# A change to a kernel

A Trainium2 kernel in raw Bass. Each change is traced through the code before it is run; then its result is given, and at the end why.

## The inputs

From the reference program:

~~~python
kernel_name = 'mk_adaln_d2_jaxref_r8_5e7a4c'
~~~

The reference program's inputs, by name, type and shape:

~~~text
L0_attn_x: float32 [8, 512, 128]
L0_attn_Wq: float32 [128, 1024]
L0_attn_Wk: float32 [128, 256]
L0_attn_Wv: float32 [128, 256]
L0_attn_Wo: float32 [1024, 128]
L0_ffn_w_gate: float32 [352, 128]
L0_ffn_w_up: float32 [352, 128]
L0_ffn_w_down: float32 [128, 352]
L0_c: float32 [8, 128]
L0_wmod: float32 [128, 768]
L1_attn_Wq: float32 [128, 128]
L1_attn_bq: float32 [128]
L1_attn_Wk: float32 [128, 128]
L1_attn_bk: float32 [128]
L1_attn_Wv: float32 [128, 128]
L1_attn_bv: float32 [128]
L1_attn_Wo: float32 [128, 128]
L1_attn_bo: float32 [128]
L1_attn_rel_bias_table: float32 [32, 16]
L1_attn_grep_W: float32 [8, 8]
L1_attn_grep_b: float32 [8]
L1_attn_grep_a: float32 [1, 16, 1, 1]
L1_ffn_w_gate: float32 [352, 128]
L1_ffn_w_up: float32 [352, 128]
L1_ffn_w_down: float32 [128, 352]
L1_c: float32 [8, 128]
L1_wmod: float32 [128, 768]
~~~

## The kernel

This version passes the check below. Parts that the changes do not touch are left out, as marked.

~~~python
from contextlib import ExitStack
import numpy as np
import concourse.bass as bass
from concourse import mybir
F32 = mybir.dt.float32
BF16 = mybir.dt.bfloat16
FP16 = mybir.dt.float16
I32 = mybir.dt.int32
ALU = mybir.AluOpType
ACT = mybir.ActivationFunctionType
X = mybir.AxisListType.X
B, L, D = 8, 512, 128
QT = L // 128
TILES = B * QT
H0, KV0, DH0 = 16, 4, 64
G0 = H0 // KV0
PAIRS = H0 // 2
LN_EPS = 1e-5
SHIFT = 1024.0
WSCALE = 1024.0
NR = 4
def modulation(nc, ctx, sb, c, wmod, out_t, out_bc, ident, tag):
    with ExitStack() as ex:
        def tsb(name, shape, dt=F32):
            return ex.enter_context(nc.sbuf_tensor(f"{tag}_{name}", shape, dt))
        def psb(name, shape, dt=F32):
            return ex.enter_context(nc.psum_tensor(f"{tag}_{name}", shape, dt))
# ... lines 28 to 37 left out
        pT = psb("pT", [D, 512])
        pM = psb("pM", [128, 2, 512])
# ... lines 40 to 47 left out
        def _(act):
            act.wait_ge(loaded, 32)
            nc.scalar.activation(e_sb[:], c_sb[:], ACT.Exp, scale=-1.0).then_inc(exped, 1)
# ... lines 51 to 69 left out
        def _(dve):
# ... lines 71 to 78 left out
            nc.vector.tensor_tensor(s_sb[:], c_sb[:], e_sb[:], ALU.mult).then_inc(silu_ok, 1)
# ... lines 80 to 87 left out
            for g in (0, 3):
                link(nc.vector.tensor_scalar(sgn[:], out_bc[:, :, g, :], 0.0, 2.0, ALU.is_ge, ALU.mult))
# ... lines 90 to 92 left out
                link(nc.vector.scalar_tensor_tensor(out=out_bc[:, :, g, :], in0=sgn[:], scalar=-1.0,
                                                    in1=mag[:], op0=ALU.add, op1=ALU.mult))
FIRST, LAST = -7, 66
LOOP_FROM, PERIOD, ROUNDS = 3, 16, 3
def pipeline():
    steps = {}
    for s in range(FIRST, LAST + 1):
        def pair(p):
            return 0 <= p < B * PAIRS
        def seq(off):
            b, r = divmod(s - off, 8)
# ... lines 104 to 134 stand in the diff
            slots[7].append(("LN", b, 2))
        if (b := seq(-6)) is not None:
            slots[4].append(("HT", b))
# ... lines 138 to 151 stand in the diff
    steps = pipeline()
    job, rope = {}, {}
    for s in range(FIRST, LAST + 1):
        for it in steps[s]:
            if it[0] in ("A", "K", "B", "M", "O", "V", "HT", "W"):
                job[it] = len(job)
            if it[0] in ("RS", "KS"):
                rope[it[1:]] = len(rope)
    ropes_in_order = list(rope)
    JOBS16 = job[("O", LOOP_FROM - 2 + PERIOD)] - job[("O", LOOP_FROM - 2)]
    ROPE16 = rope[(LOOP_FROM + 3 + PERIOD,)] - rope[(LOOP_FROM + 3,)]
    assert JOBS16 % 2 == 0 and ROPE16 % 2 == 0
    with ExitStack() as ex:
        def sb(name, shape, dt=F32):
            return ex.enter_context(nc.sbuf_tensor(f"a0_{name}", shape, dt))
        def psb(name, shape, dt=F32):
            return ex.enter_context(nc.psum_tensor(f"a0_{name}", shape, dt))
        def sem(name):
            return ex.enter_context(nc.semaphore(f"a0_{name}"))
        wq_hi = sb("wq_hi", [D, 2, H0 * DH0], FP16)
        wq_lo = sb("wq_lo", [D, 2, H0 * DH0], FP16)
        wk_hi = sb("wk_hi", [D, 2, KV0 * DH0], FP16)
        wk_lo = sb("wk_lo", [D, 2, KV0 * DH0], FP16)
# ... lines 175 to 182 stand in the diff
        stats = sb("stats", [128, QT, 6])
        mv = sb("mv", [128, QT, 2])
        veps = sb("veps", [128, QT])
        rstd = sb("rstd", [128, QT])
        xhat = sb("xhat", [128, QT, D])
# ... lines 188 to 195 stand in the diff
        qq = sb("qq", [128, 4, 2, 2, L], FP16)
        q_hl, q_hm = qq[:, :, 0, :, :], qq[0:DH0 + 1, :, 1, :, :]
        kk = sb("kk", [128, 2, KV0, 3, L], FP16)
        k_l1 = sb("k_l1", [DH0 + 1, 2, KV0, L], FP16)
        v_hi = sb("v_hi", [128, 2, QT, KV0, 66], FP16)
        v_lo = sb("v_lo", [128, 2, QT, KV0, DH0], FP16)
        nmx = sb("nmx", [128, 2, 8])
        nmx16 = sb("nmx16", [128, 2, 8], FP16)
        nmT = sb("nmT", [8, 2, 128], FP16)
        probs = sb("probs", [128, 2, QT, 2, L])
        wq = probs[:, 0, 0, :, :].rearrange("p h l -> p (h l)")
        wk = probs[:, 0, 1, 0, 0:KV0 * DH0]
        wv = probs[:, 0, 1, 0, KV0 * DH0:2 * KV0 * DH0]
        p_lo = sb("p_lo", [128, 2, QT, 2, L], FP16)
        rsum = sb("rsum", [128, 2, QT])
# ... lines 211 to 219 stand in the diff
        free = [sem("free0"), sem("free1")]
        ln_stat, ln_agg, ln_eps, ln_rstd, ln_done = (sem(n) for n in ("lnst", "lnag", "lnep", "lnrs", "lnx"))
        ht_done, v_hi_done, v_done = sem("ht"), sem("vhi"), sem("vd")
        rope_mul, rope_sum, rope_hi, rope_lo = sem("rmul"), sem("rsum"), sem("rhi"), sem("rlo")
        q_sent = [sem(f"qsent{k}") for k in range(4)]
        k_sent = [sem("ksent0"), sem("ksent1")]
        mx_done, mx16_done, mT_done = sem("mx"), sem("mx16"), sem("mT")
        m_sent = [sem("msent0"), sem("msent1")]
        s_done, exp_done, lo_pool, lo_dve = sem("sdone"), sem("edone"), sem("lop"), sem("lod")
# ... lines 229 to 237 stand in the diff
            def wait(self, s, value, per_turn):
                if self.i is not None:
                    self.eng.wait_ge(s, self.i * per_turn + value)
                elif value > 0:
                    self.eng.wait_ge(s, value)
            def pairs(self, s, count, per_pair):
                self.wait(s, count * per_pair, PERIOD * per_pair)
            def seqs(self, s, count, per_seq):
                self.wait(s, count * per_seq, 2 * per_seq)
            def jobs(self, s2, n, more):
                self.wait(s2[n % 2], n // 2 + more, JOBS16 // 2)
            def earlier(self, n, m):
                if n % 2 != m % 2:
                    self.jobs(free, m, 1)
            def ropes(self, s, count, per):
                self.wait(s, count * per, ROPE16 * per)
            def q_rows(self, p):
                self.wait(q_sent[p % 4], (p // 4 + 1) * 64, PERIOD // 4 * 64)
            def k_rows(self, b, m):
                self.wait(k_sent[m], (b + 1) * 96, 2 * 96)
            def rows_of(self, r):
                if r >= 0:
                    key = ropes_in_order[r]
                    (self.q_rows if len(key) == 1 else self.k_rows)(*key)
            def seq_index(self, b):
                return b if self.i is None else self.i * 2 + b
        def run(eng, item):
# ... lines 265 to 267 left out
            with eng.Fori(0, ROUNDS) as i:
                t = Turn(eng, i)
                for s in range(LOOP_FROM, LOOP_FROM + PERIOD):
                    for it in steps[s]:
                        item(t, it)
            for s in range(LOOP_FROM + PERIOD * ROUNDS, LAST + 1):
                for it in steps[s]:
                    item(Turn(eng, None), it)
        def x_tile(t, b, qt):
            if t.i is None:
                return x_sb[:, QT * b + qt, :]
            return x_sb[:, bass.ds(t.i * (2 * QT) + (QT * b + qt), 1), :].rearrange("p a d -> p (a d)")
        def x_seq(t, b):
            if t.i is None:
                return x_sb[:, QT * b:QT * (b + 1), :]
            return x_sb[:, bass.ds(t.i * (2 * QT) + QT * b, QT), :]
        @block.sync
# ... lines 285 to 291 stand in the diff
                if kind == "RL":
                    p, r, sl = it[1], rope[it[1:]], it[1] % 4
                    t.ropes(rope_lo, r + 1, 1)
                    for h in range(2):
                        rows = slice(DH0 * h, DH0 * (h + 1))
                        sp.dma_start(qq[0:DH0, sl, :, h, :], rhi[rows, r % NR:r % NR + 1, :].to_broadcast([DH0, 2, L])
                                     ).then_inc(q_sent[p % 4], 16)
                        sp.dma_start(qq[DH0:128, sl, 0, h, :], rlo[rows, r % NR, :]).then_inc(q_sent[p % 4], 16)
                elif kind == "KL":
                    b, m = it[1:]
                    r, par = rope[it[1:]], it[1] % 2
                    t.ropes(rope_lo, r + 1, 1)
                    for h in range(2):
                        rows, g = slice(DH0 * h, DH0 * (h + 1)), 2 * m + h
                        hi = rhi[rows, r % NR:r % NR + 1, :].to_broadcast([DH0, 2, L])
                        sp.dma_start(kk[0:DH0, par, g, 0:2, :], hi).then_inc(k_sent[m], 16)
                        sp.dma_start(kk[DH0:128, par, g, 0:3:2, :], hi).then_inc(k_sent[m], 16)
                        sp.dma_start(k_l1[0:DH0, par, g, :], rlo[rows, r % NR, :]).then_inc(k_sent[m], 16)
                elif kind == "M":
                    p = it[1]
                    t.jobs(free, job[it], 1)
                    sp.dma_start(qq[DH0:DH0 + 1, p % 4, 1, :, :].rearrange("o h (a c) -> o (h a) c", c=128),
                                 nmT[:, p % 2, :]).then_inc(m_sent[p % 2], 16)
            run(sp, item)
        @block.tensor
        def _(pe):
            pe.wait_ge(loaded, 96)
            pe.wait_ge(ready, 7)
            pe.wait_ge(swapped, 1)
# ... lines 321 to 327 stand in the diff
                    b = it[1]
# ... lines 329 to 397 stand in the diff
                        hi = probs[:, p % 2, kt, h, :].bitcast(BF16)[:, qt * 256 + 1:(qt + 1) * 256:2]
                        lo = p_lo[:, p % 2, kt, h, qt * 128:(qt + 1) * 128]
                        nc.tensor.matmul(out, hi, v_hi[:, b % 2, kt, g, 0:65], start=(kt == 0), stop=False)
                        nc.tensor.matmul(out[:, 0:DH0], hi, v_lo[:, b % 2, kt, g, :], start=False, stop=False)
                        last = nc.tensor.matmul(out, lo, v_hi[:, b % 2, kt, g, 0:65], start=False, stop=(kt == QT - 1))
                    if qt == QT - 1:
                        last.then_inc(o_done, 1)
                elif kind == "O":
                    p = it[1]
                    t.pairs(on_done, p + 1, 2)
                    for qt in range(QT):
                        last = nc.tensor.transpose(bank[:, qt * 128:(qt + 1) * 128], o_n[:, p % 2, qt, :], ident[:])
                elif kind == "W":
                    b = it[1]
                    t.earlier(n, job[("O", PAIRS * b + PAIRS - 1)])
                    for qt in range(QT):
                        for j in range(PAIRS):
                            last = nc.tensor.matmul(bank[:, qt * D:(qt + 1) * D], oT[:, j, qt * 128:(qt + 1) * 128],
                                                    wo[:, j, :], start=(j == 0), stop=(j == PAIRS - 1))
                if n is not None:
                    last.then_inc(full[n % 2], 1)
            run(pe, item)
        @block.scalar
        def _(act):
            act.wait_ge(loaded, 96)
            nc.scalar.activation(ident16[:], ident[:], ACT.Copy).then_inc(ready, 1)
            for whole, hi in ((wq, wq_hi[:, 0, :]), (wk, wk_hi[:, 0, :]), (wv, wv_hi[:])):
                nc.scalar.activation(hi, whole, ACT.Copy, scale=WSCALE).then_inc(w_hi_done, 1)
            def item(t, it):
# ... lines 427 to 433 stand in the diff
                    bi = t.seq_index(b)
                    col = (lambda k: modT[:, k, b:b + 1]) if t.i is None else (lambda k: modT[:, k, bass.ds(bi, 1)])
                    t.seqs(ht_done, b, 1)
# ... lines 437 to 452 stand in the diff
                    t.ropes(rope_sum, r + 1, 1)
                    t.rows_of(r - NR)
# ... lines 455 to 461 stand in the diff
                                         scale=1.0 / SHIFT).then_inc(mx16_done, 1)
                elif kind == "M":
                    p = it[1]
                    t.wait(m_sent[p % 2], p // 2 * 16, PERIOD // 2 * 16)
                    nc.scalar.activation(nmT[:, p % 2, :], bank[0:8, 0:64].bitcast(FP16),
                                         ACT.Copy).then_inc(free[n % 2], 1)
                elif kind == "O":
                    p = it[1]
                    b, j = divmod(p, PAIRS)
                    nc.scalar.activation(oT[:, j, :], bank, ACT.Copy).then_inc(free[n % 2], 1)
            run(act, item)
        @block.vector
        def _(dve):
            n_link = [0]
            nc.vector.memset(k_l1[DH0:DH0 + 1, :, :, :], SHIFT).then_inc(ready, 1)
            nc.vector.memset(v_hi[:, :, :, :, DH0:DH0 + 1], 1.0).then_inc(ready, 1)
            nc.vector.memset(kk[DH0:128, :, :, 1, :], 0.0).then_inc(ready, 1)
            nc.vector.memset(kk[0:DH0, :, :, 2, :], 0.0).then_inc(ready, 1)
            dve.wait_ge(loaded, 96)
            dve.wait_ge(w_hi_done, 3)
            for whole, hi, lo in ((wq, wq_hi[:, 0, :], wq_lo[:, 0, :]), (wk, wk_hi[:, 0, :], wk_lo[:, 0, :]),
                                  (wv, wv_hi[:], wv_lo[:])):
                nc.vector.scalar_tensor_tensor(out=lo, in0=whole, scalar=WSCALE, in1=hi, op0=ALU.mult,
                                               op1=ALU.subtract)
            nc.vector.drain()
            for w, heads in ((wq_hi, H0), (wq_lo, H0), (wk_hi, KV0), (wk_lo, KV0)):
# ... lines 488 to 491 left out
            def item(t, it):
                kind = it[0]
                n = job.get(it)
                if kind == "LN" and it[2] == 0:
                    b = it[1]
                    for qt in range(QT):
                        last = nc.vector.bn_stats(stats[:, qt, :], x_tile(t, b, qt))
                    nc.vector.drain()
                    for qt in range(QT):
                        last = nc.vector.bn_aggr(mv[:, qt, :], stats[:, qt, :])
                    last.then_inc(ln_agg, 1)
                elif kind == "LN" and it[2] == 2:
                    b = it[1]
                    t.seqs(ln_rstd, b + 1, 1)
                    if b >= 1:
                        t.jobs(full, job[("HT", b - 1)], 1)
                    for qt in range(QT):
# ... lines 509 to 541 stand in the diff
                elif kind == "D" and it[3] == QT - 1:
                    p, h, _ = it[1:]
                    t.wait(o_done, 2 * p + h + 1, 2 * PERIOD)
                    out = ps_o[:, h, 0:QT * 65].rearrange("p (a c) -> p a c", c=65)
                    nc.vector.reciprocal(rsum[:, h, :], out[:, :, DH0]).then_inc(o_rec, 1)
                    t.wait(o_rec, 2 * p + h + 1, 2 * PERIOD)
                    nc.vector.tensor_tensor(o_n[:, p % 2, :, h * DH0:(h + 1) * DH0], out[:, :, 0:DH0],
                                            rsum[:, h, :].unsqueeze(2).to_broadcast([128, QT, DH0]),
                                            ALU.mult).then_inc(on_done, 1)
                elif kind == "W":
                    b = it[1]
# ... lines 553 to 559 stand in the diff
        def _(pool):
            nc.gpsimd.memset(eps[:], LN_EPS).then_inc(ready, 1)
            nc.gpsimd.memset(half[:], -0.5).then_inc(ready, 1)
            pool.wait_ge(ready, 7)
            def item(t, it):
                kind = it[0]
                if kind == "LN" and it[2] == 1:
                    b = it[1]
                    t.seqs(ln_agg, b + 1, 1)
                    nc.gpsimd.tensor_tensor(veps[:], mv[:, :, 1], eps[:], ALU.add).then_inc(ln_eps, 1)
                    t.seqs(ln_eps, b + 1, 1)
                    nc.gpsimd.tensor_tensor(rstd[:], veps[:], half[:], ALU.pow).then_inc(ln_rstd, 1)
# ... lines 572 to 580 stand in the diff
                    t.ropes(rope_hi, r + 1, 1)
                    nc.gpsimd.tensor_tensor(rlo[:, r % NR, :], rot[:, r % 2, :], rhi[:, r % NR, :],
                                            ALU.subtract).then_inc(rope_lo, 1)
                elif kind == "HL":
                    b = it[1]
# ... lines 586 to 594 stand in the diff
                elif kind == "W":
                    b = it[1]
                    t.jobs(free, job[it], 1)
                    nc.gpsimd.tensor_tensor(x_seq(t, b), x_seq(t, b), yg[:], ALU.add).then_inc(x_done, 1)
            run(pool, item)
BLK = 16
INNER = 352
KB, NB = D // BLK, INNER // BLK
# ... lines 603 to 609 left out
def fp4_scales(eng, x, amax, scale, rinv):
    eng.tensor_reduce(amax, x, axis=X, op=ALU.max, apply_absolute_value=True)
    eng.drain()
    eng.tensor_scalar(scale, amax, 1.0 / 6.0, TINY, ALU.mult, ALU.max)
# ... lines 614 to 616 left out
    eng.tensor_scalar(rinv, amax, TIE_DOWN, None, ALU.mult)
    eng.drain()
def ffn_weights(nc, ex, ident, dram, tag, w_gu, w_dn):
    with ExitStack() as e2:
# ... lines 621 to 630 left out
        def _(sp):
            sp.wait_ge(zeroed, 1)
            for a, name in ((0, "w_gate"), (1, "w_up")):
                sp.dma_start(wf[:, 3 * a * D:(3 * a + 2) * D].rearrange("p (t k) -> p t k", k=D),
                             dram[name][0:256, :].rearrange("(t p) k -> p t k", p=128)).then_inc(loaded, 16)
                sp.dma_start(wf[0:96, (3 * a + 2) * D:(3 * a + 3) * D],
                             dram[name][256:INNER, :]).then_inc(loaded, 16)
            sp.dma_start(wf[:, 6 * D:], dram["w_down"]).then_inc(loaded, 16)
        @block.vector
        def _(dve):
# ... lines 641 to 644 left out
            nc.vector.tensor_tensor(wr[:], w[:], sc[:, 2, :].unsqueeze(2).to_broadcast([128, n, BLK]), ALU.mult)
# ... lines 646 to 648 left out
            nc.vector.tensor_scalar(wm[:], wm[:], MAGIC, MAGIC, ALU.mult, ALU.max)
# ... lines 650 to 652 left out
            nc.vector.tensor_tensor(wr[:], wr[:], wm[:], ALU.subtract)
            nc.vector.drain()
            nc.vector.tensor_tensor(w[:], wr[:], sc[:, 1, :].unsqueeze(2).to_broadcast([128, n, BLK]),
                                    ALU.mult).then_inc(quantized, 1)
        @block.tensor
        def _(pe):
            pe.wait_ge(quantized, 1)
            for a in range(2):
                for k, (k0, rows) in enumerate(K_TILES):
                    src = wf[0:rows, (3 * a + k) * D:(3 * a + k + 1) * D]
                    nc.tensor.transpose(pt[:, a, k0:k0 + rows], src, ident[0:rows, 0:rows])
            for k, (k0, rows) in enumerate(K_TILES):
# ... lines 665 to 668 left out
        def _(act):
# ... lines 670 to 672 left out
            for k, (k0, rows) in enumerate(K_TILES):
                nc.scalar.activation(w_dn[0:rows, k, :], pt[0:rows, 2, k * D:(k + 1) * D], ACT.Copy)
def ffn(nc, x_sb, mod_bc, ident, dram, tag):
    with ExitStack() as ex:
        def sb(name, shape, dt=F32):
            return ex.enter_context(nc.sbuf_tensor(f"{tag}_{name}", shape, dt))
        def psb(name, shape):
            return ex.enter_context(nc.psum_tensor(f"{tag}_{name}", shape, F32))
# ... lines 681 to 684 left out
        ffn_weights(nc, ex, ident, dram, tag, w_gu, w_dn)
# ... lines 686 to 706 left out
        yg = sb("yg", [128, QT, D])
        ps_h = psb("ps_h", [D, QT * 128])
        ps_gu = psb("ps_gu", [128, 2, 2, 512])
        ps_t = psb("ps_t", [128, 2, 512])
        ps_y = psb("ps_y", [128, QT, D])
# ... lines 712 to 720 left out
        def _(pe):
# ... lines 722 to 731 left out
            def turn(g, half):
# ... lines 733 to 735 left out
                for t in range(2):
                    n0 = (2 * half + t) * INNER
                    for k, (k0, rows) in enumerate(K_TILES):
# ... lines 739 to 742 left out
            def down(g, half):
# ... lines 744 to 746 left out
                for t in range(2):
                    for k, (k0, rows) in enumerate(K_TILES):
# ... lines 749 to 802 left out
        def _(dve):
            def hidden(g, half):
                dve.wait_ge(sig_ok, 2 * g + half + 1)
                part = h2[:, 2 * half:2 * half + 2, :]
                nc.vector.tensor_tensor(part, sig[:], ps_gu[:, :, 0, 0:INNER], ALU.mult)
                nc.vector.drain()
                nc.vector.tensor_tensor(part, part, ps_gu[:, :, 1, 0:INNER], ALU.mult).then_inc(gu_read, 1)
            def scaled(x, r, s, n):
                nc.vector.tensor_reduce(s[:, 0, :], x, axis=X, op=ALU.max, apply_absolute_value=True)
                nc.vector.drain()
                nc.vector.tensor_scalar(s[:, 1, :], s[:, 0, :], -1.0 / 6.0, -TINY, ALU.mult, ALU.min)
# ... lines 814 to 816 left out
                nc.vector.tensor_scalar(s[:, 2, :], s[:, 0, :], -TIE_DOWN, None, ALU.mult)
                nc.vector.drain()
                return nc.vector.tensor_tensor(r[:], x, s[:, 2, :].unsqueeze(2).to_broadcast([128, n, BLK]), ALU.mult)
            def negated_round(r, c):
# ... lines 821 to 824 left out
                return nc.vector.scalar_tensor_tensor(out=rf, in0=cf, scalar=LIFT, in1=rf, op0=ALU.add,
                                                      op1=ALU.subtract)
            for i in STEPS:
                if has(i):
                    hidden(i, 0)
                if has(i + 1):
                    g = i + 1
                    dve.wait_ge(xhat_ok, QT * (g + 1))
                    nc.vector.tensor_tensor(h[:], xhat[:], mod_bc[:, g:g + 1, 2, :].to_broadcast([128, QT, D]), ALU.mult)
# ... lines 834 to 857 left out
                if has(i - 1):
# ... lines 859 to 861 left out
                    nc.vector.tensor_tensor(yg[:], ps_y[:], mod_bc[:, g:g + 1, 3, :].to_broadcast([128, QT, D]),
                                            ALU.mult).then_inc(y_read, 1)
                    nc.vector.drain()
                    nc.vector.tensor_tensor(x, x, yg[:], ALU.add)
# ... lines 866 to 869 left out
        def _(pool):
# ... lines 871 to 874 left out
            for i in STEPS:
                if has(i - 1):
# ... lines 877 to 880 left out
                    nc.gpsimd.tensor_tensor(q2[:], r2[:], s2[:, 1, :].unsqueeze(2).to_broadcast([128, QT * NB, BLK]),
                                            ALU.mult).then_inc(q2_ok, 1)
                if has(i + 1):
# ... lines 884 to 887 left out
                    nc.gpsimd.tensor_tensor(q1[:], r1[:], s1[:, 1, :].unsqueeze(2).to_broadcast([128, QT * KB, BLK]),
                                            ALU.mult).then_inc(q1_ok, 1)
                if has(i + 2):
# ... lines 891 to 893 left out
                    nc.gpsimd.tensor_tensor(negm[:], consts[:, 2, :], mv[:, :, 0], ALU.subtract)
# ... lines 895 to 899 left out
                    nc.gpsimd.tensor_tensor(shift[:], negm[:], rstd[:], ALU.mult).then_inc(rstd_ok, 1)
# ... lines 901 to 905 left out
def layer1_weights(nc, ex, mod_bc, ident, dram, tag, w_all, b_hl, wo_g, bo_hl, bias, grep_a):
    with ExitStack() as e2:
# ... lines 908 to 925 left out
        loaded, masked, turned, biased, b_hi_ok, lo_ok, moved = (
            e2.enter_context(nc.semaphore(f"{tag}_{n}"))
            for n in ("loaded", "masked", "turned", "biased", "bhi", "lo", "moved"))
# ... lines 929 to 932 left out
        def _(sp):
            loads = [(w[:, k, :], dram[n]) for k, n in enumerate(("wq", "wk", "wv", "wo"))]
            loads += [(mask[:], dram["mask"]), (bq[:], dram["bq"].rearrange("(p o) -> p o", o=1)),
                      (gb[:], dram["gb"].rearrange("(o n) -> o n", o=1)),
                      (table[:].rearrange("p n h -> p (n h)"),
                       dram["table"].rearrange("(o n) h -> o (n h)", o=1).to_broadcast([128, NBUCK * H1])),
# ... lines 939 to 961 left out
        def _(dve):
# ... lines 963 to 981 left out
            nc.vector.tensor_tensor(bo_lo[:], bo_g[:], bo_hl[0:1, :], ALU.subtract).then_inc(lo_ok, 1)
# ... lines 983 to 998 left out
def layer1_attention(nc, x_sb, modT, mod_bc, ident, dram):
    tag = "a1"
    with ExitStack() as ex:
        def sb(name, shape, dt=F32):
            return ex.enter_context(nc.sbuf_tensor(f"{tag}_{name}", shape, dt))
        def psb(name, shape):
            return ex.enter_context(nc.psum_tensor(f"{tag}_{name}", shape, F32))
# ... lines 1006 to 1046 left out
        free = [sem("free0"), sem("free1")]
# ... lines 1048 to 1050 left out
        job = {}
# ... lines 1052 to 1070 left out
        def wait_full(eng, *key):
            n = job[key]
            eng.wait_ge(full[n % 2], n // 2 + 1)
        def wait_free(eng, *key):
            n = job[key]
            if n >= 2:
                eng.wait_ge(free[n % 2], n // 2)
# ... lines 1078 to 1082 left out
        def _(pe):
            pe.wait_ge(ready, 1)
            def turn_in(r):
                pe.wait_ge(xhat_ok, B * (r + 1))
                for half in range(2):
# ... lines 1088 to 1091 left out
                    last.then_inc(full[job["HT", r, half] % 2], 1)
            def project(r, b):
# ... lines 1094 to 1098 left out
                nc.tensor.matmul(out, ones[:], b_hl[:, cols], start=False,
                                 stop=True).then_inc(full[job["KVG", r, b] % 2], 1)
            for r in range(-1, QT + 1):
# ... lines 1102 to 1105 left out
                if has(r - 1):
                    pe.wait_ge(on_ok, r)
                    for half in range(2):
# ... lines 1109 to 1112 left out
                        last.then_inc(full[job["OT", r - 1, half] % 2], 1)
# ... lines 1114 to 1116 left out
                if has(r - 1):
                    for half in range(2):
                        wait_free(pe, "Y", r - 1, half)
                        bank = bank_of("Y", r - 1, half)
                        turned_out = job["OT", r - 1, half]
                        pe.wait_ge(free[turned_out % 2], turned_out // 2 + 1)
# ... lines 1123 to 1127 left out
                        last.then_inc(full[job["Y", r - 1, half] % 2], 1)
# ... lines 1129 to 1148 left out
        def _(act):
# ... lines 1150 to 1157 left out
            def modulate(r):
                if r >= 1:
                    act.wait_ge(q_ok, r)
                for half in range(2):
# ... lines 1162 to 1168 left out
                    last.then_inc(free[job["HT", r, half] % 2], 1)
            def keep(r, b):
# ... lines 1171 to 1175 left out
                nc.scalar.activation(qkvg[:, r % 2, b, cols], bank_of("KVG", r, b)[:, 0:cols.stop - cols.start],
                                     ACT.Copy).then_inc(free[job["KVG", r, b] % 2], 1)
            for r in range(-1, QT + 1):
# ... lines 1179 to 1183 left out
                if has(r - 1):
                    if r >= 2:
                        wait_full(act, "Y", r - 2, 1)
                    for half in range(2):
                        wait_full(act, "OT", r - 1, half)
                        nc.scalar.activation(oT[:, half * HB:(half + 1) * HB, :].rearrange("p b n -> p (b n)"),
                                             bank_of("OT", r - 1, half), ACT.Copy
                                             ).then_inc(free[job["OT", r - 1, half] % 2], 1)
# ... lines 1192 to 1199 left out
                if has(r):
# ... lines 1201 to 1204 left out
                    nc.scalar.activation(ps_p[:], score[:, 0:HB, :, :], ACT.Exp).then_inc(prob_ok, 1)
                    nc.scalar.activation(prob[:], score[:, HB:B, :, :], ACT.Exp).then_inc(prob_ok, 1)
        @block.gpsimd
        def _(pool):
# ... lines 1209 to 1212 left out
            def spread(r):
# ... lines 1214 to 1221 left out
                nc.gpsimd.tensor_tensor(shift[:, r % 2, :], negm[:], rstd[:, r % 2, :], ALU.mult).then_inc(rstd_ok, 1)
# ... lines 1223 to 1225 left out
            for r in range(QT):
# ... lines 1227 to 1229 left out
                for t in range(HB, B):
                    nc.gpsimd.tensor_tensor(s_prod[:, t, :, :],
                                            qkvg[:, r % 2, t:t + 1, 0:D].to_broadcast([128, B, D]),
                                            qkvg[:, r % 2, :, D:2 * D], ALU.mult).then_inc(s_mul_pool, 1)
                pool.wait_ge(gate_ok, r + 1)
                nc.gpsimd.tensor_tensor(gbias[:], gate[:].unsqueeze(2).to_broadcast([128, B, B, H1]), bias[:],
                                        ALU.mult).then_inc(gbias_ok, 1)
# ... lines 1237 to 1239 left out
                for t in range(HB, B):
                    if r >= 1:
                        pool.wait_ge(p_sum, B * r)
                    nc.gpsimd.tensor_tensor(p_prod[:, t, :, :].rearrange("p s (h d) -> p s h d", d=DH1),
                                            prob[:, t - HB, :, :].unsqueeze(3).to_broadcast([128, B, H1, DH1]),
                                            qkvg[:, r % 2, :, 2 * D:3 * D].rearrange("p s (h d) -> p s h d", d=DH1),
                                            ALU.mult).then_inc(p_mul_pool, 1)
        @block.vector
        def _(dve):
# ... lines 1249 to 1258 left out
            def score_sum(t, per, n):
                s, value = (s_mul_dve, per * HB + t + 1) if t < HB else (s_mul_pool, per * HB + t - HB + 1)
                dve.wait_ge(s, value)
                nc.vector.tensor_reduce(score[:, t, :, :].rearrange("p s h -> p (s h)"),
                                        s_prod[:, t, :, :].rearrange("p s (h d) -> p (s h) d", d=DH1),
                                        axis=X, op=ALU.add).then_inc(s_sum, 1)
            def normalise_out(r):
# ... lines 1266 to 1268 left out
                nc.vector.tensor_tensor(o_n[:].rearrange("p t (h d) -> p t h d", d=DH1),
                                        ps_o[:].rearrange("p t (h d) -> p t h d", d=DH1),
                                        rden[:].unsqueeze(3).to_broadcast([128, B, H1, DH1]),
                                        ALU.mult).then_inc(on_ok, 1)
            def residual(r):
                for half in range(2):
                    wait_full(dve, "Y", r, half)
                    x = x_tiles(r, half * HB, (half + 1) * HB)
                    nc.vector.tensor_tensor(x, bank_of("Y", r, half).rearrange("p (b d) -> p b d", d=D), x,
                                            ALU.add).then_inc(free[job["Y", r, half] % 2], 1)
            statistics(0)
            statistics(1)
            for r in range(QT):
# ... lines 1282 to 1293 left out
                for k in range(HB):
                    nc.vector.tensor_tensor(s_prod[:, k, :, :], ps_q[:, k:k + 1, :].to_broadcast([128, B, D]),
                                            qkvg[:, r % 2, :, D:2 * D], ALU.mult).then_inc(s_mul_dve, 1)
# ... lines 1297 to 1313 left out
                nc.vector.tensor_tensor(score[:], score[:], mx[:].unsqueeze(2).to_broadcast([128, B, B, H1]),
                                        ALU.subtract).then_inc(score_ok, 1)
# ... lines 1316 to 1318 left out
                for k in range(HB):
                    if r >= 1:
                        dve.wait_ge(p_sum, B * (r - 1) + 2 * k + 1)
                    nc.vector.tensor_tensor(p_prod[:, k, :, :].rearrange("p s (h d) -> p s h d", d=DH1),
                                            ps_p[:, k, :, :].unsqueeze(3).to_broadcast([128, B, H1, DH1]),
                                            qkvg[:, r % 2, :, 2 * D:3 * D].rearrange("p s (h d) -> p s h d", d=DH1),
                                            ALU.mult).then_inc(p_mul_dve, 1)
# ... lines 1326 to 1334 left out
        def sb(name, shape, dt=F32):
            return ex.enter_context(nc.sbuf_tensor(name, shape, dt))
# ... lines 1337 to 1372 left out
def tables():
# ... lines 1374 to 1376 left out
    cos = np.tile(np.cos(emb).T, (2, 1)).astype(np.float32) / np.float32(WSCALE)
    sin = np.sin(emb).T.astype(np.float32) / np.float32(WSCALE)
    sin[:DH0 // 2] *= -1
    sin = np.tile(sin, (2, 1))
# ... lines 1381 to 1395 left out
~~~

## The check

Each version is built for the chip and then run in the instruction-level simulator with its race detector on. The run must end, and the outputs must be finite and agree with the reference within bounds. A version can fail by a data race, a semaphore race, a deadlock, NaN or inf, wrong values, a read of memory that it has not written, or a refusal by the build. The simulator fills memory that was never written with NaN and refuses most reads of bytes that still belong to an earlier tile. The race detector takes semaphore waits and drains, with what follows from them, as order. Queue order serves between TensorE's matmuls and transposes, except in the row-tile case below; on another engine it does not order a compute instruction's write after an earlier compute instruction's read, whatever the distance. It also counts as data races, when nothing orders them, two engines on one PSUM bank and 32-partition quadrant, reads included; two matmuls from different row tiles of one tiling mode into one bank and quadrant; and two Pool instructions in which different Q7 cores both read or both write the same 16 partitions, the cores being counted from each operand's start partition. A wait on an engine's compute instruction covers its earlier compute instructions. Most reads of SBUF or PSUM bytes last written under another tensor's name are refused, padding included.

## Change 1, to the kernel above

~~~diff
--- before.py
+++ after.py
@@ -104,31 +104,32 @@
             return b if r == 0 and 0 <= b < B else None
         slots = [[] for _ in range(8)]
         if pair(s):
-            for kt in range(QT):
-                slots[2 * kt].append(("C", s, kt))
+            for i in range(8):
+                slots[i].append(("C", s, i))
         if (b := seq(10)) is not None:
             slots[0].append(("W", b))
-        if pair(s + 1):
-            slots[0].append(("MX", s + 1))
-        if pair(s - 2):
-            slots[2].append(("O", s - 2))
+        if pair(s + 2):
+            for i in range(4):
+                slots[2 * i].append(("B", s + 2, i))
         if pair(s + 3):
-            slots[1].append(("A", s + 3, 0))
-            slots[2].append(("A", s + 3, 1))
+            slots[1].append(("A", s + 3))
             slots[3].append(("RS", s + 3))
             slots[4].append(("RH", s + 3))
-            slots[5].append(("RL", s + 3))
+            slots[7].append(("RL", s + 3))
         if pair(s + 1):
-            slots[3].append(("M", s + 1))
-        if pair(s + 2):
-            for i in range(8):
-                slots[i].append(("B", s + 2, i))
+            slots[2].append(("MX", s + 1))
+            slots[4].append(("M", s + 1))
+        if pair(s - 2):
+            slots[3].append(("O", s - 2))
         if pair(s - 1):
-            for n, k in enumerate((2, 3, 4, 5, 6, 6, 7, 7)):
-                slots[k].append(("D", s - 1, n // 4, n % 4))
+            slots[0].append(("L", s - 1, 7))
+            for n, k in enumerate((0, 1, 2, 3, 4, 5)):
+                slots[k].append(("D", s - 1, (n + 2) // 4, (n + 2) % 4))
         if pair(s):
-            for n, k in enumerate((1, 1, 3, 3, 5, 5, 7, 7)):
-                slots[k].append(("L", s, n // 2, n % 2))
+            for n in range(2):
+                slots[6 + n].append(("D", s, 0, n))
+            for i in range(7):
+                slots[i + 1].append(("L", s, i))
         if (b := seq(-7)) is not None:
             slots[5].append(("LN", b, 0))
             slots[6].append(("LN", b, 1))
@@ -138,14 +139,12 @@
             slots[5].append(("HL", b))
         if (b := seq(-5)) is not None:
             for m in range(2):
-                slots[3 + m].append(("K", b, m, 0))
-                slots[3 + m].append(("K", b, m, 1))
-                slots[5 + m].append(("KS", b, m))
-                slots[6 + m].append(("KH", b, m))
-                slots[7].append(("KL", b, m))
+                slots[2 + 3 * m].append(("K", b, m))
+                slots[4 + 2 * m].append(("KS", b, m))
+                slots[5 + 2 * m].append(("KH", b, m))
+                slots[6 + m].append(("KL", b, m))
         if (b := seq(-4)) is not None:
-            slots[5].append(("V", b, 0))
-            slots[6].append(("V", b, 1))
+            slots[5].append(("V", b))
         steps[s] = [it for sl in slots for it in sl]
     return steps
 def layer0_attention(nc, x_sb, modT, mod_bc, ident, dram):
@@ -175,8 +174,7 @@
         wv_hi = sb("wv_hi", [D, KV0 * DH0], FP16)
         wv_lo = sb("wv_lo", [D, KV0 * DH0], FP16)
         wo = sb("wo", [128, PAIRS, D])
-        cos = sb("cos", [128, L])
-        sin = sb("sin", [128, L])
+        cossin = sb("cossin", [128, 2, L])
         ident16 = sb("ident16", [128, 128], FP16)
         half = sb("half", [128, QT])
         eps = sb("eps", [128, QT])
@@ -188,8 +186,7 @@
         hT = sb("hT", [D, L])
         hT_hi = sb("hT_hi", [D, 2, L], FP16)
         hT_lo = sb("hT_lo", [D, 2, L], FP16)
-        rc = sb("rc", [128, 2, L])
-        rs = sb("rs", [128, 2, L])
+        rcs = sb("rcs", [128, 2, 2, L])
         rot = sb("rot", [128, 2, L])
         rhi = sb("rhi", [128, NR, L], FP16)
         rlo = sb("rlo", [128, NR, L], FP16)
@@ -211,9 +208,9 @@
         o_n = sb("o_n", [128, 2, QT, 128])
         oT = sb("oT", [128, PAIRS, L])
         yg = sb("yg", [128, QT, D])
-        ps_s = psb("ps_s", [128, 2, 2, L])
+        ps_s = psb("ps_s", [128, 2, L])
         ps_o = psb("ps_o", [128, 2, 512])
-        ps_m = psb("ps_m", [128, 2, 512])
+        ps_m = psb("ps_m", [128, 2, 2, 512])
         loaded, ready = sem("loaded"), sem("ready")
         swapped, w_hi_done = sem("swapped"), sem("whi")
         full = [sem("full0"), sem("full1")]
@@ -229,9 +226,8 @@
         o_done, o_rec, on_done, oT_done, wo_done, yg_done, x_done = (
             sem(n) for n in ("od", "orec", "ond", "otd", "wod", "ygd", "xd"))
         block = ex.enter_context(nc.Block())
-        LO_ENGINE = ["pool"] * 6 + ["dve"] * 2
-        N_DVE = LO_ENGINE.count("dve")
-        N_POOL = 8 - N_DVE
+        LO_DVE, LO_POOL = (2, 6), (0, 1, 3, 4, 5, 7)
+        N_DVE, N_POOL = len(LO_DVE), len(LO_POOL)
         class Turn:
             def __init__(self, eng, i):
                 self.eng, self.i = eng, i
@@ -285,7 +281,7 @@
         def _(sp):
             for dst, src in ((wq, dram["wq"]), (wk, dram["wk"]), (wv, dram["wv"]),
                              (wo[:], dram["wo"].rearrange("(j p) n -> p j n", p=128)),
-                             (cos[:], dram["cos"]), (sin[:], dram["sin"])):
+                             (cossin[:, 0, :], dram["cos"]), (cossin[:, 1, :], dram["sin"])):
                 sp.dma_start(dst, src).then_inc(loaded, 16)
             def item(t, it):
                 kind = it[0]
@@ -321,7 +317,7 @@
             def item(t, it):
                 kind = it[0]
                 n = job.get(it)
-                bank = ps_m[:, n % 2, :] if n is not None else None
+                bank = ps_m[:, n % 2, 0, :] if n is not None else None
                 if n is not None:
                     t.jobs(free, n, 0)
                 if kind == "HT":
@@ -329,69 +325,63 @@
                     t.seqs(ln_done, b + 1, QT)
                     for qt in range(QT):
                         last = nc.tensor.transpose(bank[:, qt * 128:(qt + 1) * 128], xhat[:, qt, :], ident[:])
-                elif kind == "A":
-                    p, swap = it[1:]
-                    b, j = divmod(p, PAIRS)
+                elif kind in ("A", "K"):
+                    b, j = divmod(it[1], PAIRS) if kind == "A" else it[1:]
+                    w_hi, w_lo = (wq_hi, wq_lo) if kind == "A" else (wk_hi, wk_lo)
                     t.seqs(ht_done, b + 1, 1)
-                    hi, lo = (w[:, swap, j * 128:(j + 1) * 128] for w in (wq_hi, wq_lo))
-                    nc.tensor.matmul(bank, hi, hT_hi[:, b % 2, :], start=True, stop=False)
-                    nc.tensor.matmul(bank, hi, hT_lo[:, b % 2, :], start=False, stop=False)
-                    last = nc.tensor.matmul(bank, lo, hT_hi[:, b % 2, :], start=False, stop=True)
-                elif kind == "K":
-                    b, m, swap = it[1:]
-                    t.seqs(ht_done, b + 1, 1)
-                    hi, lo = (w[:, swap, m * 128:(m + 1) * 128] for w in (wk_hi, wk_lo))
-                    nc.tensor.matmul(bank, hi, hT_hi[:, b % 2, :], start=True, stop=False)
-                    nc.tensor.matmul(bank, hi, hT_lo[:, b % 2, :], start=False, stop=False)
-                    last = nc.tensor.matmul(bank, lo, hT_hi[:, b % 2, :], start=False, stop=True)
+                    for swap in range(2):
+                        out = ps_m[:, n % 2, swap, :]
+                        hi, lo = (w[:, swap, j * 128:(j + 1) * 128] for w in (w_hi, w_lo))
+                        nc.tensor.matmul(out, hi, hT_hi[:, b % 2, :], start=True, stop=False)
+                        nc.tensor.matmul(out, hi, hT_lo[:, b % 2, :], start=False, stop=False)
+                        last = nc.tensor.matmul(out, lo, hT_hi[:, b % 2, :], start=False, stop=True)
                 elif kind == "V":
-                    b, v = it[1:]
-                    for k in range(2):
-                        qt = 2 * v + k
+                    b = it[1]
+                    for qt in range(QT):
                         hi, lo = (w[:, b % 2, qt * 128:(qt + 1) * 128] for w in (hT_hi, hT_lo))
-                        part = bank[:, k * 256:(k + 1) * 256]
+                        part = ps_m[:, n % 2, qt // 2, qt % 2 * 256:(qt % 2 + 1) * 256]
                         nc.tensor.matmul(part, hi, wv_hi[:], start=True, stop=False)
                         nc.tensor.matmul(part, hi, wv_lo[:], start=False, stop=False)
                         last = nc.tensor.matmul(part, lo, wv_hi[:], start=False, stop=True)
                 elif kind == "B":
                     p, i = it[1:]
                     b, j = divmod(p, PAIRS)
-                    h, qt = divmod(i, QT)
                     r = rope[(p,)]
                     if i == 0:
                         t.ropes(rope_hi, r + 1, 1)
                         if j == 0:
                             for m in range(2):
                                 t.k_rows(b, m)
-                    last = nc.tensor.matmul(bank, rhi[:, r % NR, qt * 128:(qt + 1) * 128],
-                                            kk[:, b % 2, 2 * j // G0, 1 + h, :], start=True, stop=True)
+                    for k in range(2):
+                        h, qt = divmod(2 * i + k, QT)
+                        last = nc.tensor.matmul(ps_m[:, n % 2, k, :], rhi[:, r % NR, qt * 128:(qt + 1) * 128],
+                                                kk[:, b % 2, 2 * j // G0, 1 + h, :], start=True, stop=True)
                 elif kind == "M":
                     p = it[1]
                     t.pairs(mx16_done, p + 1, 1)
                     last = nc.tensor.transpose(bank[0:8, 0:64].bitcast(FP16), nmx16[:, p % 2, :], ident16[:])
                 elif kind == "C":
-                    p, kt = it[1:]
+                    p, i = it[1:]
+                    h, kt = divmod(i, QT)
                     b, j = divmod(p, PAIRS)
                     g = 2 * j // G0
-                    if kt == 0:
+                    if i == 0:
                         t.q_rows(p)
                         t.wait(m_sent[p % 2], (p // 2 + 1) * 16, PERIOD // 2 * 16)
-                    t.wait(exp_done, 4 * p + kt - 1, 4 * PERIOD)
-                    for h in range(2):
-                        nc.tensor.matmul(ps_s[:, kt % 2, h, :], kk[:, b % 2, g, 0, kt * 128:(kt + 1) * 128],
-                                         q_hl[:, p % 4, h, :], start=True, stop=False)
-                        last = nc.tensor.matmul(ps_s[:, kt % 2, h, :], k_l1[:, b % 2, g, kt * 128:(kt + 1) * 128],
-                                                q_hm[:, p % 4, h, :], start=False, stop=True)
-                    last.then_inc(s_done, 1)
+                    t.wait(exp_done, 8 * p + i - 1, 8 * PERIOD)
+                    nc.tensor.matmul(ps_s[:, i % 2, :], kk[:, b % 2, g, 0, kt * 128:(kt + 1) * 128],
+                                     q_hl[:, p % 4, h, :], start=True, stop=False)
+                    nc.tensor.matmul(ps_s[:, i % 2, :], k_l1[:, b % 2, g, kt * 128:(kt + 1) * 128],
+                                     q_hm[:, p % 4, h, :], start=False, stop=True).then_inc(s_done, 1)
                 elif kind == "D":
                     p, h, qt = it[1:]
                     b, j = divmod(p, PAIRS)
                     g = 2 * j // G0
                     if h == 0 and qt == 0:
-                        t.pairs(lo_pool, p + 1, N_POOL)
-                        t.pairs(lo_dve, p + 1, N_DVE)
-                        t.jobs(free, job[("V", b, 1)], 1)
+                        t.jobs(free, job[("V", b)], 1)
                     if qt == 0:
+                        t.wait(lo_pool, p * N_POOL + sum(i < QT * (h + 1) for i in LO_POOL), N_POOL * PERIOD)
+                        t.wait(lo_dve, p * N_DVE + sum(i < QT * (h + 1) for i in LO_DVE), N_DVE * PERIOD)
                         t.wait(on_done, 2 * (p - 1) + h + 1, 2 * PERIOD)
                     out = ps_o[:, h, qt * 65:qt * 65 + 65]
                     for kt in range(QT):
@@ -427,7 +417,7 @@
                 kind = it[0]
                 n = job.get(it)
                 if kind in ("HT", "V", "M", "O"):
-                    bank = ps_m[:, n % 2, :]
+                    bank = ps_m[:, n % 2, 0, :]
                     t.jobs(full, n, 1)
                 if kind == "HT":
                     b = it[1]
@@ -437,16 +427,17 @@
                     nc.scalar.activation(hT_hi[:, b % 2, :], bank, ACT.Identity, bias=col(0), scale=col(1))
                     nc.scalar.activation(hT[:], bank, ACT.Identity, bias=col(0), scale=col(1)).then_inc(free[n % 2], 1)
                 elif kind == "V":
-                    b, v = it[1:]
-                    nc.scalar.activation(v_hi[:, b % 2, 2 * v:2 * v + 2, :, 0:DH0],
-                                         bank.rearrange("p (a g d) -> p a g d", a=2, d=DH0),
+                    b = it[1]
+                    nc.scalar.activation(v_hi[:, b % 2, :, :, 0:DH0],
+                                         ps_m[:, n % 2, :, :].rearrange("p a (c g d) -> p (a c) g d", c=2, d=DH0),
                                          ACT.Copy, scale=1.0 / WSCALE).then_inc(v_hi_done, 1)
                 elif kind == "C":
-                    p, kt = it[1:]
-                    t.wait(s_done, 4 * p + kt + 1, 4 * PERIOD)
+                    p, i = it[1:]
+                    h, kt = divmod(i, QT)
+                    t.wait(s_done, 8 * p + i + 1, 8 * PERIOD)
                     if kt == 0:
-                        t.pairs(o_done, p - 1, 2)
-                    nc.scalar.activation(probs[:, p % 2, kt, :, :], ps_s[:, kt % 2, :, :], ACT.Exp,
+                        t.wait(o_done, 2 * (p - 2) + h + 1, 2 * PERIOD)
+                    nc.scalar.activation(probs[:, p % 2, kt, h, :], ps_s[:, i % 2, :], ACT.Exp,
                                          scale=DH0 ** -0.5).then_inc(exp_done, 1)
                 elif kind in ("RH", "KH"):
                     r = rope[it[1:]]
@@ -455,7 +446,7 @@
                     nc.scalar.activation(rhi[:, r % NR, :], rot[:, r % 2, :], ACT.Copy).then_inc(rope_hi, 1)
                 elif kind == "MX":
                     p = it[1]
-                    t.jobs(free, job[("B", p, 7)], 1)
+                    t.jobs(free, job[("B", p, 3)], 1)
                     if p >= 2:
                         t.jobs(full, job[("M", p - 2)], 1)
                     nc.scalar.activation(nmx16[:, p % 2, :], nmx[:, p % 2, :], ACT.Copy,
@@ -509,33 +500,30 @@
                         nc.vector.tensor_scalar(xhat[:, qt, :], x_tile(t, b, qt), mv[:, qt, 0:1], rstd[:, qt:qt + 1],
                                                 ALU.subtract, ALU.mult).then_inc(ln_done, 1)
                 elif kind in ("A", "K"):
-                    swap = it[-1]
-                    r = rope[it[1:-1]]
+                    r = rope[it[1:]]
                     t.jobs(full, n, 1)
-                    if swap == 0:
-                        t.ropes(rope_sum, r - 1, 1)
-                    nc.vector.tensor_tensor((rs if swap else rc)[:, r % 2, :], ps_m[:, n % 2, :],
-                                            (sin if swap else cos)[:], ALU.mult).then_inc(free[n % 2], 1)
+                    t.ropes(rope_sum, r - 1, 1)
+                    nc.vector.tensor_tensor(rcs[:, r % 2, :, :], ps_m[:, n % 2, :, :], cossin[:],
+                                            ALU.mult).then_inc(free[n % 2], 1)
                 elif kind == "V":
-                    b, v = it[1:]
-                    t.wait(v_hi_done, 2 * b + v + 1, 4)
-                    for k in range(2):
-                        last = nc.vector.scalar_tensor_tensor(
-                            out=v_lo[:, b % 2, 2 * v + k, :, :],
-                            in0=ps_m[:, n % 2, k * 256:(k + 1) * 256].rearrange("p (g d) -> p g d", d=DH0),
-                            scalar=1.0 / WSCALE, in1=v_hi[:, b % 2, 2 * v + k, :, 0:DH0],
-                            op0=ALU.mult, op1=ALU.subtract)
-                    last.then_inc(free[n % 2], 1)
+                    b = it[1]
+                    t.wait(v_hi_done, b + 1, 2)
+                    nc.vector.scalar_tensor_tensor(
+                        out=v_lo[:, b % 2, :, :, :],
+                        in0=ps_m[:, n % 2, :, :].rearrange("p a (c g d) -> p (a c) g d", c=2, d=DH0),
+                        scalar=1.0 / WSCALE, in1=v_hi[:, b % 2, :, :, 0:DH0],
+                        op0=ALU.mult, op1=ALU.subtract).then_inc(free[n % 2], 1)
                 elif kind == "B":
                     p, i = it[1:]
                     if i == 0:
                         t.pairs(mx16_done, p - 1, 1)
                     t.jobs(full, n, 1)
-                    nc.vector.tensor_reduce(nmx[:, p % 2, i:i + 1], ps_m[:, n % 2, :], axis=X, op=ALU.max,
+                    nc.vector.tensor_reduce(nmx[:, p % 2, 2 * i:2 * i + 2], ps_m[:, n % 2, :, :], axis=X, op=ALU.max,
                                             negate=True).then_inc(free[n % 2], 1)
-                elif kind == "L" and LO_ENGINE[2 * it[2] + it[3]] == "dve":
-                    p, kt, h = it[1:]
-                    t.wait(exp_done, 4 * p + kt + 1, 4 * PERIOD)
+                elif kind == "L" and it[2] in LO_DVE:
+                    p, i = it[1:]
+                    h, kt = divmod(i, QT)
+                    t.wait(exp_done, 8 * p + i + 1, 8 * PERIOD)
                     pr = probs[:, p % 2, kt, h, :]
                     nc.vector.tensor_tensor(p_lo[:, p % 2, kt, h, :], pr, pr.bitcast(BF16)[:, 1:2 * L:2],
                                             ALU.subtract).then_inc(lo_dve, 1)
@@ -553,7 +541,7 @@
                     t.jobs(full, n, 1)
                     bi = t.seq_index(b)
                     ga = mod_bc[:, b:b + 1, 0, :] if t.i is None else mod_bc[:, bass.ds(bi, 1), 0, :]
-                    nc.vector.tensor_tensor(yg[:], ps_m[:, n % 2, :].rearrange("p (a d) -> p a d", d=D),
+                    nc.vector.tensor_tensor(yg[:], ps_m[:, n % 2, 0, :].rearrange("p (a d) -> p a d", d=D),
                                             ga.to_broadcast([128, QT, D]), ALU.mult).then_inc(free[n % 2], 1)
             run(dve, item)
         @block.gpsimd
@@ -572,9 +560,9 @@
                 elif kind in ("RS", "KS"):
                     key = it[1:]
                     r = rope[key]
-                    t.jobs(free, job[("A" if kind == "RS" else "K",) + key + (1,)], 1)
+                    t.jobs(free, job[("A" if kind == "RS" else "K",) + key], 1)
                     t.ropes(rope_lo, r - 1, 1)
-                    nc.gpsimd.tensor_tensor(rot[:, r % 2, :], rc[:, r % 2, :], rs[:, r % 2, :],
+                    nc.gpsimd.tensor_tensor(rot[:, r % 2, :], rcs[:, r % 2, 0, :], rcs[:, r % 2, 1, :],
                                             ALU.add).then_inc(rope_sum, 1)
                 elif kind in ("RL", "KL"):
                     r = rope[it[1:]]
@@ -586,9 +574,10 @@
                     t.jobs(free, job[("HT", b)], 1)
                     nc.gpsimd.tensor_tensor(hT_lo[:, b % 2, :], hT[:], hT_hi[:, b % 2, :],
                                             ALU.subtract).then_inc(ht_done, 1)
-                elif kind == "L" and LO_ENGINE[2 * it[2] + it[3]] == "pool":
-                    p, kt, h = it[1:]
-                    t.wait(exp_done, 4 * p + kt + 1, 4 * PERIOD)
+                elif kind == "L" and it[2] in LO_POOL:
+                    p, i = it[1:]
+                    h, kt = divmod(i, QT)
+                    t.wait(exp_done, 8 * p + i + 1, 8 * PERIOD)
                     pr = probs[:, p % 2, kt, h, :]
                     nc.gpsimd.tensor_tensor(p_lo[:, p % 2, kt, h, :], pr, pr.bitcast(BF16)[:, 1:2 * L:2],
                                             ALU.subtract).then_inc(lo_pool, 1)
~~~

### Trace

1. Hunks in order.
- `pipeline`: C becomes 8 items, B 4, A/K/V one item each; L/D/MX/M/O move; RL goes from slot 5 to 7; KS to 4/6, KH to 5/7, KL to 6/7.
- SBUF: `cos`/`sin` become `cossin`, `rc`/`rs` become `rcs`.
- PSUM: `ps_s` [128,2,512], `ps_m` [128,2,2,512].
- `LO_DVE`, `LO_POOL` replace the engine list.
- SP loads into `cossin`.
- PE: A/K/V/B use two banks per job, C one bank, D waits per head.
- ACT: V whole, C per head, MX waits on `("B", p, 3)`.
- DVE: joint rotary multiply, whole V, two maxima per B, L by index.
- Pool: RS/KS read `rcs`, L by index.

2. PSUM and SBUF space. `ps_s` 2 banks + `ps_o` 2 + `ps_m` 4 = 8, where it was 4+2+2. `cossin` and `rcs` hold exactly what the old pairs held. Each matmul output stays at 512 fp32 columns or fewer, one bank. Closed.

3. Job parity. Per 8 steps: 8·(A1+B4+M1+O1)=56, plus HT, K×2, V, W = 61; per 16 steps 122, even. Ropes: 16+4=20, even and divisible by NR=4. The loop's bank indices repeat properly. Job n+2 waits `free[n % 2]` for job n, so increments by ACT and DVE are ordered.

4. C and `ps_s`. C(p,i) writes bank i%2 after `exp_done` >= 8p+i-1. For p=0, i=2 the value is 1, so exp 0 has read the bank; i=7 needs 6, which is exp 5. `probs` for p, h waits `o_done` 2(p-2)+h+1; for p=2, h=0 that is 1, set by D(0,0,3) in step 1 slot 1. Closed.

5. D and `p_lo`. Head 0 waits for 3 Pool and 1 DVE parts (i=0,1,3 and 2), issued by slot 4, and D(p,0,0) sits in slot 6. Head 1 needs all 8; L(p,7) is in slot 0 of the next step and D(p,1,0) in slot 2. `on_done` for p=1, h=0 is 1, from D(0,0,3) in step 1 slot 1. No cycle arises. Every `probs` tile is covered through its L's `exp_done` wait.

6. B, MX, M. Columns 2i:2i+2 equal h·4+qt of the two matmuls, so eight columns fill in order. MX(s+1) in slot 2 of step s follows B(s+1,3) in slot 6 of step s-1 and waits its free. DVE overwrites `nmx` only after `mx16_done` p-1. Closed. V in `ps_m[:, n % 2, :, :]` maps qt to (qt//2, qt%2), and `p a (c g d) -> p (a c) g d` restores it; DVE waits `v_hi_done` b+1, so the two readers of the banks do not meet.

7. Rotary buffers `rcs`: A/K waits `rope_sum` r-1, so rope r-2 has been summed before its slot is rewritten. `rhi` rope r+4 is reached at the earliest by RH(p+2) in step p-1, whose A follows B(p,3) on PE; TensorE matmuls complete in program order. Closed.

8. `rot` has two slots, r%2. Is the order of the L-side readers still rope order? Step 3 is the first with both pair and K items (at s=-5, `pair(-2)` is false). With s=3, b=1, call RS(6) rope r; KS(1,0) is r+1 and KS(1,1) is r+2. Pool's rotary items:
- slot 3: RS(6) writes `rot[r%2]`.
- slot 4: KS(1,0) writes `rot[(r+1)%2]`.
- slot 6: KL(1,0), then KS(1,1), which writes `rot[(r+2)%2]`, the same slot as rope r.
- slot 7: RL(6) reads `rot[r%2]`, then KL(1,1).
In slot 6 the m=0 turn appends KL before the m=1 turn appends KS. Before the change RL was in slot 5 and KS(b,1) in slot 6, so RL came first.

9. Does `t.ropes(rope_lo, r - 1, 1)` close it? For KS(1,1) with index r+2 it asks for `rope_lo` >= r+1. Ropes 0..r-1 gave r increments, and KL(1,0), though it is rope r+1, gives the next: r+1. The wait passes, yet rope r has not been read by Pool. The count assumes increments in rope order, and the new slots break that.

10. What orders RL(6) behind the KS(1,1) write? RL waits `t.ropes(rope_hi, r + 1, 1)`, which speaks of RH(6) on ACT; that ran before KS(1,1) and does not follow from it. `rope_sum` r+3 is awaited only by KH(1,1) on ACT and RL does not wait on KH. KL(1,1), which would need `rope_hi` r+3, comes after RL. So two Pool instructions touch `rot[:, r % 2, :]`, a write then a read, with only queue order. The kernel itself puts waits on `ln_eps` between such Pool pairs. The Trainium skill's GPSIMD Engine Reference says completion gates what waits on the semaphore and does not hold back the next Pool instruction. This is an unordered access. The values are wrong too: `rlo` becomes rope r+2's sum minus rope r's `rhi`.

11. Does anything hang first? SP's KL(1,0) asks `rope_lo` >= r+2, reached once Pool runs RL(6); Pool waits on no SP item there except older ones. KH(1,1) needs rows of r-2, sent in earlier steps. No deadlock.

12. Weighing: steps up to 2 show ordered accesses, and step 3 brings the `rot` reuse on every schedule, since it is fixed program order. The wrong numbers would show only in the final comparison, while the race detector meets the unordered Pool write and read of `rot` during the run. The forecast is a data race in `rot` between KS(b,1) and RL(8b-2), with wrong values behind it.

Verdict before the run: it fails with a data race (chance of passing: 4 in 100).

### Result

The version failed with a data race.

~~~text
RaceCondition: Single-core race (core 0)
READ(a0_rot) without proper synchronization with prior op WRITE(a0_rot) which is Pool instruction #56, but this READ is only synchronized with Pool instructions through #55.
Prior Instruction I-9468 :  PL TensorTensor wait:S[a0_rlo]>=R[Pool_tmp_9465] out=[dt.float32@a0_rot_set:[[1024, 128], [1, 512]]] in=[dt.float32@a0_rcs_set:[[2048, 128], [1, 512]], dt.float32@a0_rcs_set+512:[[2048, 128], [1, 512]]] op=AluOpType.add  update:S[a0_rsum]++1
Current Instruction I-9470 :  PL TensorTensor wait:S[a0_rhi]>=R[Pool_tmp_9465] out=[dt.float16@a0_rlo_set:[[2048, 128], [1, 512]]] in=[dt.float32@a0_rot_set:[[1024, 128], [1, 512]], dt.float16@a0_rhi_set:[[2048, 128], [1, 512]]] op=AluOpType.subtract  update:S[a0_rlo]++1
~~~

## Trying a fix

Steps 8 to 10 found this fault: Pool #56, I-9468, is the KS(b,1) write of `a0_rot`, and I-9470 is the later RL(8b-2) read. RL must precede KL(b,0) and KS(b,1) on Pool, so that the `rope_lo` count is in rope order.

~~~diff
--- before.py
+++ after.py
@@ -116,5 +116,5 @@
             slots[3].append(("RS", s + 3))
             slots[4].append(("RH", s + 3))
-            slots[7].append(("RL", s + 3))
+            slots[6].append(("RL", s + 3))
         if pair(s + 1):
             slots[2].append(("MX", s + 1))
~~~

In slot 6 RL is appended ahead of KL(b,0) and KS(b,1), so `rope_lo` reaches r+1 only when rope r has been read, and KS(b,1) waits for exactly that. RH in slot 4 still precedes RL, so no cycle is added, and no space changes. RL now also comes before the Pool part L(s,5), whose counts are unaffected. The remaining risk is another fault in the regrouped jobs that the race hid. Chance of passing: 88 in 100.

The patched version passed the check.

The run passed: with RL in slot 6 the detector meets no unordered access, and the job, PSUM and `probs` hunks stand in the same passing run, none of them tested alone. The patched version was not run on a chip. The patch cures the fault. It gives up the change's slot 7 for RL in every pair step, so that the Pool part L(s,5) now follows RL.

## Why change 1 failed

The check's rule, from its message, is that a Pool read needs synchronization with the prior Pool write; queue order is not enough. Before the change, slot 5 put RL ahead of both KL items and of KS(b,1), so the wait on `rope_lo` counted the read of the slot about to be rewritten.

A chip would be harmed (not run). By the code's order RL(6) takes rope 10's sum and subtracts rope 8's `rhi`. The GPSIMD page has each core take the instructions in turn, so the old sum is gone.

The trace in hindsight. The forecast was right, and by the real cause. Steps 8 and 9 decided it, and they hold. At step 3, r is 8.

Step 10 has one false phrase: "awaited only by KH(1,1) on ACT". The A of rope r+4 on DVE also waits `rope_sum` r+3, value 11, through `t.ropes(rope_sum, r - 1, 1)`. It belongs to a later step and gives RL(6) no order.

The result settles that the race is met before the wrong values are reported. The patched version differs only in RL's slot, so it keeps the PSUM, `probs` and V changes of steps 2 to 7, which the check accepts.

To carry over. When a schedule change moves a buffer's reader, list one engine's items in order at a step where two item kinds share the ring, and check that a counting wait such as `rope_lo` still counts the reader of the slot being rewritten.
